# A change to a kernel

A Trainium2 kernel in raw Bass. Each change is traced through the code before it is run; then its result is given, and at the end why.

## The inputs

From the reference program:

~~~python
kernel_name = 'mk_flamingo_gated_d1_seqx_r4_173a1c'
~~~

The reference program's inputs, by name, type and shape:

~~~text
x: float32 [2, 1024, 256]
ctx_1024: float32 [2, 154, 256]
mask_BxS2_bf1: bool [2, 154]
g_xattn: float32 [1]
g_ffn: float32 [1]
L0_xattn_Wq: float32 [256, 256]
L0_xattn_bq: float32 [256]
L0_xattn_Wk: float32 [256, 256]
L0_xattn_bk: float32 [256]
L0_xattn_Wv: float32 [256, 256]
L0_xattn_bv: float32 [256]
L0_xattn_Wo: float32 [256, 256]
L0_xattn_bo: float32 [256]
L0_ffn_Wg: float32 [256, 8]
L0_ffn_W1: float32 [8, 256, 1024]
L0_ffn_b1: float32 [8, 1024]
L0_ffn_W2: float32 [8, 1024, 256]
L0_ffn_b2: float32 [8, 256]
~~~

## The kernel

This version passes the check below. Parts that the changes do not touch are left out, as marked.

~~~python
from contextlib import ExitStack
import concourse.bass as bass
import numpy as np
from concourse import mybir
P = 128
F32, F16, I32, U8 = mybir.dt.float32, mybir.dt.float16, mybir.dt.int32, mybir.dt.uint8
ALU = mybir.AluOpType
ACT = mybir.ActivationFunctionType
AX_X = mybir.AxisListType.X
N_HEADS = 16
TOP_K = 2
EPS = 1e-5
RSQRT_MAGIC = 0x5F3759DF
MASKED = -10000.0
TILES_PER_UNIT = 2
def build(nc, x, ctx, mask, g_xattn, g_ffn, wq, bq, wk, bk, wv, bv, wo, bo, wg, w1, b1, w2, b2, out):
    B, L, D = x.shape
    S = ctx.shape[1]
    E = wg.shape[1]
    F = w1.shape[2]
    N = B * L
    T = N // P
    HD = D // N_HEADS
    VC = 32
    KC = D // P
    NPAIR = N_HEADS // 2
    UT = TILES_PER_UNIT * P
    U = N // UT
    UNITS_PER_BATCH = L // UT
    S2 = S - P
    SP = P + 32
    FC = F // P
    NT = (N * TOP_K + E * (P - 1)) // P
    TAB = (NT + 7) // 8 * 8
    W_CHUNK = 1024
    W_SCALE = 64.0
    PLACES = 8
    LEAD, LAST_LEAD = 3, 2
    CATCH_UP = 2 * NT - 10
    EXPERTS_PER_LOAD = 8
    assert D == 256 and HD == 16 and 0 < S2 <= 32 and E == 8
    ROW_ONE = 96
    ROW_MAX = 97
    ROWS = ROW_MAX + N_HEADS
    SCORE_SCALE = 1.0 / float(np.sqrt(HD))
    MASK_ADDEND = MASKED / SCORE_SCALE
    x_t = x.rearrange("b l d -> (b l) d").rearrange("(t p) d -> p t d", p=P)
    out_t = out[0:N, :].rearrange("(t p) d -> p t d", p=P)
    xn2_dram = nc.dram_tensor("xn2_scratch", [N, D + E], F32).ap()
    xn2_t = xn2_dram.rearrange("(t p) d -> p t d", p=P)
    es = ExitStack()
    with es:
        def sb(name, shape, dt=F32):
            return es.enter_context(nc.sbuf_tensor(name, shape, dt))
        def sem(name):
            return es.enter_context(nc.semaphore(name))
# ... lines 57 to 90 left out
        with ExitStack() as es_tail:
# ... lines 92 to 97 left out
            stats, mv = sb("stats", [P, 2, 6]), sb("mv", [P, 2, 2])
            var, rstd = sb("var", [P, 2]), sb("rstd", [P, 2])
            recip = sb("recip", [P, 2, N_HEADS])
            with ExitStack() as es_attn:
                es = es_attn
                qst_spare = sb("qst2", [P, NPAIR, UT], F16)
                qh, ql = sb("qh", [P, KC, UT], F16), sb("ql", [P, KC, UT], F16)
                xn = sb("xn", [P, 2, D])
                xnT = xn
                kst = sb("kst", [P, B, NPAIR, 2, SP], F16)
                kst_late.append(sb("kst_late1", [P, NPAIR, 2 * (SP - P)], F16))
                v_a.append(sb("v_a1", [P, N_HEADS, VC]))
                v_b.append(sb("v_b1", [P, 4, 4, VC]))
                qst = [sb(f"qst{i}", [P, NPAIR, UT], F16) for i in range(2)] + [qst_spare]
                mv1, rstd1 = sb("mv1", [P, T, 2]), sb("rstd1", [P, T])
                rowmax, negmax = sb("rowmax", [P, 2 * N_HEADS]), sb("negmax", [P, 2 * N_HEADS])
                negmaxT = sb("negmaxT", [2 * N_HEADS, P], F16)
                probs = sb("probs", [P, 3, 2, UT])
            with ExitStack() as es_route:
                es = es_route
                ahead = sb("ahead", [P, T, E, E], F16)
                sig, gate_rows, rank = sb("sig", [P, T, E]), sb("gate_rows", [P, T, E]), sb("rank", [P, T, E])
                chosen16, chosen = sb("chosen16", [P, T * E], F16), sb("chosen", [P, TOP_K, T, E])
                sb("first_ranks_end", [P, 8192 - 2048 - 3 * 512 - 256 - 1024], U8)
                at_place, tab_rhs = sb("at_place", [P, TOP_K * T, P], F16), sb("tab_rhs", [P, TOP_K * T, TAB], F16)
                before, ones = sb("before", [P, P], F16), sb("ones", [P, P], F16)
                iota_slot, iota_tile = sb("iota_slot", [P, P], F16), sb("iota_tile", [P, TAB], F16)
                token_no, spare_row = sb("token_no", [P, TOP_K * T]), sb("spare_row", [P, 1])
                picked = sb("picked", [P, TOP_K, T, E])
                n_int, n_tiles, tile_end, tile_base, no_add = (sb("n_int", [P, E], I32), sb("n_tiles", [P, E]), sb("tile_end", [P, E]),
                                                                sb("tile_base", [P, E]), sb("no_add", [P, E]))
# ... lines 129 to 143 left out
        bank = [es.enter_context(nc.psum_tensor(f"bank{i}", [P, 512], F32)) for i in range(8)]
        XT_BANKS, Y_BANKS, H_BANKS = bank[4:6], bank[6:8], bank[0:4]
        K_BANKS, V_BANKS = bank[6:8], (bank[3], bank[2])
        S2_BANKS, PV_BANKS, A_BANK, Q_BANK, S1_BANKS = bank[0:2], bank[2:4], bank[4], bank[5], bank[6:8]
        x_loaded = [sem(f"x_loaded{u}") for u in range(U)]
        ctx_loaded, mask_loaded, kq_bias_loaded, bias_loaded = (sem(n) for n in ("ctx_loaded", "mask_loaded", "kq_bias_loaded", "bias_loaded"))
        wk_loaded, wq_loaded, wv_loaded, wo_loaded = (sem(f"{n}_loaded") for n in ("wk", "wq", "wv", "wo"))
        kst_zeroed, ident_zeroed, consts_made, select_made = sem("kst_zeroed"), sem("ident_zeroed"), sem("consts_made"), sem("select_made")
        mask_row_made, mask_row_landed, tanh_made = sem("mask_row_made"), sem("mask_row_landed"), sem("tanh_made")
        ctx_turned, ctxT0_made, ctxT1_made = sem("ctx_turned"), sem("ctxT0_made"), sem("ctxT1_made")
        w_turned, wT_made, b1_turned, b1_made = sem("w_turned"), sem("wT_made"), sem("b1_turned"), sem("b1_made")
        kv_filled, kv_made, mask_made = sem("kv_filled"), sem("kv_made"), sem("mask_made")
        kst_sp_landed, kst_pool_landed = sem("kst_sp_landed"), sem("kst_pool_landed")
        v_made, ctx_late_made, kst_late_made = sem("v_made"), sem("ctx_late_made"), sem("kst_late_made")
        bo_gated = sem("bo_gated")
        dve_step = sem("dve_step")
        ln1_done, x_biased = sem("ln1_done"), sem("x_biased")
        moments1_made, var1_made, rstd1_made = sem("moments1_made"), sem("var1_made"), sem("rstd1_made")
        neg_half_made, v_zeroed = sem("neg_half_made"), sem("v_zeroed")
        moments_made, var_made, rstd_made = sem("moments_made"), sem("var_made"), sem("rstd_made")
        pv_evac = sem("pv_evac")
        a_filled, a_evac, q_filled, q_high, q_free = sem("a_filled"), sem("a_evac"), sem("q_filled"), sem("q_high"), sem("q_free")
        qst_landed = [sem(f"qst_landed{i}") for i in range(3)]
        max_landed = [sem(f"max_landed{i}") for i in range(3)]
        s1_filled, rowmax_done, negmax_done = sem("s1_filled"), sem("rowmax_done"), sem("negmax_done")
        s2_filled, exp_done, pv_done = sem("s2_filled"), sem("exp_done"), sem("pv_done")
        x2_done, ln2_done = sem("x2_done"), sem("ln2_done")
        xn2_stored = sem("xn2_stored")
        consts2_made = sem("consts2_made")
        w_staged, w_used, w_ready = [sem("w_staged0"), sem("w_staged1")], sem("w_used"), sem("w_ready")
        w_high, w_setup_ready = sem("w_high"), sem("w_setup_ready")
        chosen_made, ranked, rhs_made, tab_filled = sem("chosen_made"), sem("ranked"), sem("rhs_made"), sem("tab_filled")
        places_found, squares_made, first_marked, second_marked, late_marked = (sem(n) for n in (
# ... lines 177 to 185 left out
        h_used, y_made, scattered = sem("h_used"), sem("y_made"), sem("scattered")
        def x_unit(u):
            return X_early[:, 2 * u:2 * u + 2, :] if u < 2 else X_late[:, 2 * u - 4:2 * u - 2, :]
        ITEMS = NPAIR + 2
        FRAMES = range(U + 2)
        def live(u):
            return 0 <= u < U
        A_USES = [("xT", 0), ("xT", 1), ("xT", 2), ("maxT", 0)]
        A_USES += [(k, u + d) for u in FRAMES for k, d in (("xn2T", -2), ("outT", -1), ("attnT", -1), ("maxT", 1), ("xT", 3)) if live(u + d) and (k, u + d) != ("outT", U - 1)]
        Q_USES = [("q", 0), ("q", 1), ("q", 2)]
        Q_USES += [(k, u + d) for u in FRAMES for k, d in (("logits", -2), ("outT", -1), ("wo", -1), ("q", 3)) if live(u + d) and (k, u + d) != ("outT", U - 1)]
        a_nth = {use: n + 1 for n, use in enumerate(A_USES)}
        q_nth = {use: n + 1 for n, use in enumerate(Q_USES)}
        EARLY, NEXT, LATE = slice(0, T - 4), slice(T - 4, T - 2), slice(T - 2, T)
        LAST_TURN = bank[6:8]
        TAB_BANK = bank[6]
        QST_PER_USE, MAX_PER_USE = 12 * 16, 2 * 16
        KST_SP, KST_POOL = 16 * 8, 16 * 16
        def item_heads(i):
            return ("pair", i - 1 - i // 5) if i % 5 else ("late", i // 5)
        chunks = [(w1[e, k * P:(k + 1) * P, :], *(W1[:, v, e, k * F * 2:(k + 1) * F * 2].bitcast(F16) for v in range(2)))
                  for e in range(E) for k in range(KC)]
# ... lines 208 to 210 left out
        SETUP_CHUNKS = 4
        W_SLOTS = {u: ((0, 3, 7), (0, 3, 6, 8))[u % 2] if 0 < u < U else (3, 5, 8) if u == 0 else () for u in FRAMES}
# ... lines 213 to 215 left out
        FIRST_NORMS = [(0,), (1, 2, 3)] + [(u,) for u in range(4, U)]
        first_norm_of = {u: n + 1 for n, units in enumerate(FIRST_NORMS) for u in units}
        def max_items(u, i):
            return [(u + 1, NPAIR + 2 * i + k) for k in range(2)] if i < 4 else [(u + 2, 2 * (i - 6) + k) for k in range(2)] if i >= 6 else []
        def stack_keys(engine, grp, src, rs, landed):
            for r in rs:
                row = 32 * grp + 16 * (r % 2)
                engine.dma_start(kst[row:row + 16, :, r // 2:NPAIR:4, r % 2, 0:S],
                                 src[16 * r:16 * r + 16, :, :, :].rearrange("p b c s -> p (b c) s")).then_inc(landed, 16)
        def send_query_high(engine, v, groups=(0, 2)):
            for grp in groups:
                for r in range(4):
                    engine.dma_start(qst[v % 3][32 * grp:32 * grp + 32, r:NPAIR:4, :],
                                     qh[32 * r:32 * r + 32, :, :]).then_inc(qst_landed[v % 3], 16)
        def send_query_low(engine, v):
            for r in range(4):
                engine.dma_start(qst[v % 3][32:64, r:NPAIR:4, :],
                                 ql[32 * r:32 * r + 32, :, :]).then_inc(qst_landed[v % 3], 16)
        block = es.enter_context(nc.Block())
        @block.sync
        def _(sp):
            sp.dma_start(ctx_a[:, :, :], ctx[:, 0:P, :].rearrange("b s d -> s b d")).then_inc(ctx_loaded, 16)
            sp.dma_start(ctx_b[:, :, :], ctx[:, P:S, :].rearrange("b s d -> s b d")).then_inc(ctx_loaded, 16)
            sp.dma_start(x_unit(0), x_t[:, 0:2, :]).then_inc(x_loaded[0], 16)
            for n, w, loaded in ((0, wq, wq_loaded), (2, wv, wv_loaded), (3, wo, wo_loaded)):
                sp.dma_start(W_nat[:, n, :, :], w.rearrange("(c p) d -> p c d", p=P)).then_inc(loaded, 16)
            for u in range(1, 4):
                sp.dma_start(x_unit(u), x_t[:, 2 * u:2 * u + 2, :]).then_inc(x_loaded[u], 16)
            sp.wait_ge(kst_zeroed, 2)
            sp.wait_ge(kv_made, 2 * KC - 1)
# ... lines 246 to 253 left out
            for u in range(4, U):
                sp.dma_start(x_unit(u), x_t[:, 2 * u:2 * u + 2, :]).then_inc(x_loaded[u], 16)
            def send_maxima(v):
                sp.wait_ge(a_evac, a_nth["maxT", v])
                for j in range(2):
                    sp.dma_start(qst[v % 3][ROW_MAX:ROWS, :, j * P:(j + 1) * P],
                                 negmaxT[16 * j:16 * j + 16, :].unsqueeze(1).broadcast_to([16, NPAIR, P])
                                 ).then_inc(max_landed[v % 3], 16)
            def send_query(v):
                sp.wait_ge(q_high, v + 1)
                if v >= 3:
                    sp.wait_ge(s2_filled, ITEMS * (v - 2))
                send_query_high(sp, v)
                sp.wait_ge(q_free, q_nth["q", v])
                send_query_low(sp, v)
            send_query(1)
            send_maxima(0)
            send_query(2)
            for u in FRAMES:
# ... lines 273 to 277 left out
                if live(u - 1):
                    v = u - 1
                    sp.wait_ge(ln2_done, v + 1)
                    sp.dma_start(xn2_t[:, 2 * v:2 * v + 2, 0:D], xn2[:, :, :]).then_inc(xn2_stored, 16)
                    sp.dma_start(out_t[:, 2 * v:2 * v + 2, :], x_unit(v)).then_inc(x2_stored, 16)
                    if v == 0:
                        sp.dma_start(out[N:N + P, :], X_early[:, 0, :]).then_inc(x2_stored, 16)
# ... lines 285 to 290 left out
            sp.wait_ge(scattered, 16 * NT)
        @block.gpsimd
        def _(pool):
            nc.gpsimd.memset(ident[:, :], 0.0).then_inc(ident_zeroed, 1)
            nc.gpsimd.memset(pad_mask[:, :], 1.0).then_inc(ident_zeroed, 1)
            pool.wait_ge(ident_zeroed, 2)
            nc.gpsimd.affine_select(out=ident[:, :], in_=ident[:, :], compare_op=ALU.not_equal, fill=1.0, base=0,
                                    pattern=[[-1, P]], channel_multiplier=1).then_inc(consts_made, 1)
            for j in range(4):
                pool.wait_ge(consts_made, j + 1)
                part = pad_mask[32 * j:32 * j + 32, :]
                nc.gpsimd.affine_select(out=part, in_=part, compare_op=ALU.is_ge, fill=0.0, base=S2 - 1,
                                        pattern=[[0, 1]], channel_multiplier=-1).then_inc(consts_made, 1)
            pool.wait_ge(consts_made, 5)
            for b in range(B):
                nc.gpsimd.memset(kst[:, b, :, :, :].bitcast(F32), 0.0).then_inc(kst_zeroed, 1)
            pool.wait_ge(kst_zeroed, B)
            two_ones = float(np.array([1.0, 1.0], np.float16).view(np.float32)[0])
            for b in range(B):
                sel = kst[ROW_ONE:ROW_ONE + 32, b, :, :, 0:S].bitcast(F32).rearrange("p n a s -> p (n a) s")
                nc.gpsimd.affine_select(out=sel, in_=sel, compare_op=ALU.not_equal, fill=two_ones, base=-1,
                                        pattern=[[-1, N_HEADS], [0, S // 2]], channel_multiplier=1).then_inc(select_made, 1)
            pool.wait_ge(select_made, B)
            nc.gpsimd.memset(neg_half[:, :], -0.5).then_inc(neg_half_made, 1)
            for b in range(B):
                nc.gpsimd.memset(v_b[b][:, :, :, :], 0.0).then_inc(v_zeroed, 1)
                nc.gpsimd.memset(v_a[b][:, :, :], 0.0).then_inc(v_zeroed, 1)
            def first_rstd(n):
                units = FIRST_NORMS[n]
                tiles = slice(2 * units[0], 2 * units[-1] + 2)
                pool.wait_ge(moments1_made, n + 1)
                nc.gpsimd.tensor_scalar(var1[:, tiles], mv1[:, tiles, 1], EPS, None, ALU.add).then_inc(var1_made, 1)
                pool.wait_ge(var1_made, n + 1)
                nc.gpsimd.tensor_tensor(rstd1[:, tiles], var1[:, tiles], neg_half[:, 0:2 * len(units)], ALU.pow).then_inc(rstd1_made, 1)
            pool.wait_ge(neg_half_made, 1)
            first_rstd(0)
            def load(n):
                src = chunks[n][0]
                dst = W_stage[n % 2][:, :]
                if len(src.shape) == 3:
                    dst = dst.rearrange("p (c d) -> p c d", c=4)
                pool.dma_start(dst, src).then_inc(w_staged[n % 2], 16)
            pool.wait_ge(x_loaded[0], 16)
            load(0)
            pool.wait_ge(kst_zeroed, 2)
            pool.wait_ge(kv_made, 2 * KC - 1)
            stack_keys(pool, 1, kh, range(8), kst_pool_landed)
            first_rstd(1)
            pool.wait_ge(kv_made, 2 * KC)
            stack_keys(pool, 2, kl, range(8), kst_pool_landed)
            load(1)
            pool.wait_ge(select_made, B)
            def second_rstd(v):
                pool.wait_ge(moments_made, v + 1)
                nc.gpsimd.tensor_scalar(var[:, :], mv[:, :, 1], EPS, None, ALU.add).then_inc(var_made, 1)
                pool.wait_ge(var_made, v + 1)
                nc.gpsimd.tensor_tensor(rstd[:, :], var[:, :], neg_half[:, 0:2], ALU.pow).then_inc(rstd_made, 1)
            for n, (_, high, low) in enumerate(chunks):
                if n >= SETUP_CHUNKS:
                    u, i = w_steps[n - SETUP_CHUNKS]
                    if i == W_SLOTS[u][1] and u + 4 < U:
                        first_rstd(u + 2)
                    if i == next(j for j in W_SLOTS[u] if j >= 6) and u >= 1:
                        second_rstd(u - 1)
                if n in bias_at:
                    u = bias_at[n]
                    pool.wait_ge(bo_gated, 1)
                    pool.wait_ge(ln1_done, u + 1)
                    nc.gpsimd.tensor_tensor(x_unit(u), x_unit(u),
                                            bias_o[:, :].unsqueeze(1).broadcast_to([P, 2, D]), ALU.add).then_inc(x_biased, 1)
                if n < SETUP_CHUNKS:
                    pool.wait_ge(w_high, n + 1)
                    nc.gpsimd.tensor_tensor(low, W_stage[n % 2][:, :], high, ALU.subtract).then_inc(w_setup_ready, 1)
                if n + 2 < len(chunks):
                    if n < SETUP_CHUNKS:
                        pool.wait_ge(w_setup_ready, n + 1)
                    else:
                        pool.wait_ge(w_ready, n + 1 - SETUP_CHUNKS)
                    load(n + 2)
            pool.wait_ge(pv_done, ITEMS * U)
            nc.gpsimd.memset(ones[:, :], 1.0).then_inc(consts2_made, 1)
            nc.gpsimd.memset(before[:, :], 1.0).then_inc(consts2_made, 1)
            pool.wait_ge(consts2_made, 2)
            nc.gpsimd.affine_select(out=before[:, :], in_=before[:, :], compare_op=ALU.is_gt, fill=0.0, base=0,
                                    pattern=[[1, P]], channel_multiplier=-1).then_inc(consts2_made, 1)
            exact = dict(allow_small_or_imprecise_dtypes=True)
            nc.gpsimd.iota(iota_slot[:, :], pattern=[[1, P]], base=0, channel_multiplier=0, **exact).then_inc(consts2_made, 1)
            nc.gpsimd.iota(iota_tile[:, :], pattern=[[1, TAB]], base=0, channel_multiplier=0, **exact).then_inc(consts2_made, 1)
            nc.gpsimd.iota(token_no[:, :], pattern=[[0, TOP_K], [P, T]], base=1, channel_multiplier=1, **exact).then_inc(consts2_made, 1)
            nc.gpsimd.iota(spare_row[:, :], pattern=[[0, 1]], base=N + 1, channel_multiplier=1, **exact).then_inc(consts2_made, 1)
            second_rstd(U - 1)
            def gather(t):
                if t >= 3:
                    pool.wait_ge(xt_filled, t - 2)
                    pool.wait_ge(gate_weighed, t - 2)
                nc.gpsimd.indirect_dma_start(out=xg[t % 3][:, :], out_offset=None, in_=xn2_dram,
                                             in_offset=bass.IndirectOffsetOnAxis(ap=gather_tab[:, t:t + 1], axis=0)
                                             ).then_inc(gathered[t % 3], 16)
            def scatter(t):
                pool.wait_ge(y_made, t + 1)
                if t >= 1:
                    pool.wait_ge(scattered, 16 * t)
                nc.gpsimd.indirect_dma_start(out=out, out_offset=bass.IndirectOffsetOnAxis(ap=scatter_tab[:, t:t + 1], axis=0),
                                             in_=y_sb[t % 3][:, :], in_offset=None, compute_op=ALU.add).then_inc(scattered, 16)
            pool.wait_ge(xn2_stored, 16 * U)
            pool.wait_ge(gates_stored, 16 * 3)
# ... lines 397 to 407 left out
        BIAS_DMAS = 6
        @block.scalar
        def _(act):
            act.dma_start(W_nat[:, 1, :, :], wk.rearrange("(c p) d -> p c d", p=P)).then_inc(wk_loaded, 16)
            act.dma_start(mask_u8[:, :], mask.rearrange("b s -> (b s)").partition_broadcast(P)).then_inc(mask_loaded, 16)
            with nc.allow_non_contiguous_dma(reason="bias columns"):
                act.dma_start(bias_k[:, :], bk.rearrange("(c p) -> p c", p=P)).then_inc(kq_bias_loaded, 16)
                act.dma_start(bias_q[:, :], bq.rearrange("(c p) -> p c", p=P)).then_inc(kq_bias_loaded, 16)
            def weights_high(n):
                if n == E * KC:
                    act.wait_ge(x2_stored, 16 * 3)
                    pass
                act.wait_ge(w_staged[n % 2], 16 * (n // 2 + 1))
                ins = nc.scalar.activation(chunks[n][1], W_stage[n % 2][:, :], ACT.Copy, scale=W_SCALE)
                if n < SETUP_CHUNKS:
                    ins = nc.scalar.activation(W_stage[n % 2][:, :], W_stage[n % 2][:, :], ACT.Copy, scale=W_SCALE)
                ins.then_inc(w_high, 1)
            def evacuate_values(v, n):
                act.wait_ge(pv_done, ITEMS * v + 5 * (n + 1))
                if v >= 1:
                    act.wait_ge(q_filled, q_nth["outT", v - 1])
                nc.scalar.activation(outT[:, n, :], PV_BANKS[n][:, :], ACT.Copy).then_inc(pv_evac, 1)
            def evacuate_x(v):
                act.wait_ge(a_filled, a_nth["xT", v])
                if v >= 1:
                    act.wait_ge(q_filled, q_nth["q", v - 1])
                nc.scalar.activation(xnT[:, :, :].rearrange("p c t -> p (c t)"), A_BANK[:, :], ACT.Copy).then_inc(a_evac, 1)
            def query_high(v):
                act.wait_ge(q_filled, q_nth["q", v])
                if v >= 1:
                    act.wait_ge(qst_landed[(v - 1) % 3], QST_PER_USE * ((v - 1) // 3 + 1))
                for c in range(KC):
                    ins = nc.scalar.activation(qh[:, c, :], Q_BANK[:, c * UT:(c + 1) * UT], ACT.Identity, bias=bias_q[:, c:c + 1])
                ins.then_inc(q_high, 1)
            def evacuate_maxima(v):
                act.wait_ge(a_filled, a_nth["maxT", v])
                if v >= 1:
                    act.wait_ge(max_landed[(v - 1) % 3], MAX_PER_USE * ((v - 1) // 3 + 1))
                nc.scalar.activation(negmaxT[:, :], A_BANK[0:2 * N_HEADS, 0:P], ACT.Copy).then_inc(a_evac, 1)
            def clip_rows(tiles):
                for t in tiles:
                    n = T + t
                    ins = nc.scalar.activation(at_place[:, n, :], at_place[:, n, :], ACT.Relu, scale=token_neg[:, n:n + 1], bias=token_no[:, n:n + 1])
                return ins
            act.wait_ge(ctx_turned, 1)
# ... lines 453 to 495 left out
            for u in FRAMES:
                for i in range(ITEMS):
                    if live(u):
# ... lines 499 to 502 left out
                        nc.scalar.activation(probs[:, g % 3, :, :].rearrange("p a t -> p (a t)"), S2_BANKS[g % 2][:, :],
                                             ACT.Exp, scale=SCORE_SCALE).then_inc(exp_done, 1)
                    if u == 0 and i == 1:
                        weights_high(3)
                    if i == 0 and live(u - 1):
                        evacuate_values(u - 1, 1)
                    if i == 0 and live(u - 2):
                        v = u - 2
                        act.wait_ge(a_filled, a_nth["xn2T", v])
                        act.wait_ge(q_filled, q_nth["wo", v])
                        nc.scalar.activation(xn2T[:, :, :, :].rearrange("p j c t -> p (j c t)"), A_BANK[:, :], ACT.Copy).then_inc(a_evac, 1)
                    if i == 1 and live(u - 2):
                        v = u - 2
                        act.wait_ge(q_filled, q_nth["logits", v])
                        nc.scalar.activation(Z[:, 2 * v:2 * v + 2, :].rearrange("p j e -> p (j e)"), Q_BANK[:, 0:2 * E],
                                             ACT.Exp, scale=-1.0).then_inc(q_free, 1)
                    if i == 4 and live(u - 1):
                        v = u - 1
                        act.wait_ge(a_filled, a_nth["attnT", v])
                        if v >= 1:
                            act.wait_ge(q_filled, q_nth["logits", v - 1])
                        nc.scalar.activation(attnT[:, :, :, :].rearrange("p j c t -> p (j c t)"), A_BANK[:, :], ACT.Copy).then_inc(a_evac, 1)
                    if u == U and i == 5:
                        act.wait_ge(places_found, 1)
                        for t in range(EARLY.start, EARLY.stop):
                            ins = nc.scalar.activation(at_place[:, T + t, :], iota_slot[:, :], ACT.Square, bias=place_neg[:, 1, t:t + 1])
                        ins.then_inc(squares_made, 1)
                        act.wait_ge(squares_made, 1)
                        clip_rows(range(EARLY.start, EARLY.stop // 2))
                    if u == U + 1 and i == 2:
                        clip_rows(range(EARLY.stop // 2, EARLY.stop)).then_inc(second_marked, 1)
                    if i == 5 and live(u + 1):
# ... lines 535 to 543 left out
            def to_high(t):
                act.wait_ge(xt_filled, t + 1)
                if t >= 3:
                    act.wait_ge(h_filled, 2 * (t - 2))
                nc.scalar.activation(xh[t % 3][:, :], XT_BANKS[t % 2][:, 0:KC * P], ACT.Copy).then_inc(xh_made, 1)
            act_expert = [act.alloc_register(f"act_expert{t}") for t in range(TAB)]
            def load_experts(t):
                act.reg_load(act_expert[t:t + EXPERTS_PER_LOAD], expert_col[0:1, t:t + EXPERTS_PER_LOAD])
            def gelu(s):
# ... lines 553 to 561 left out
                for m in range(FC // 2):
                    ins = nc.scalar.activation(h32[s % 4][:, m * P:(m + 1) * P], H_BANKS[s % 4][:, m * P:(m + 1) * P],
                                               ACT.Gelu_apprx_tanh, scale=1.0 / W_SCALE, bias=biases[m])
                ins.then_inc(gelu_done, 1)
            act.wait_ge(experts_made, 1)
# ... lines 567 to 575 left out
        def _(dve):
            steps = [0]
            def step(ins):
                steps[0] += 1
                ins.then_inc(dve_step, 1)
                dve.wait_ge(dve_step, steps[0])
# ... lines 582 to 585 left out
            def row_moments(src, stats, mv):
                for j in range(2 * len(src)):
                    ins = nc.vector.bn_stats(stats[:, j, :], src[j // 2][:, j % 2, :])
                step(ins)
                for j in range(2 * len(src)):
                    ins = nc.vector.bn_aggr(mv[:, j, :], stats[:, j, :])
                return ins
            def normalise(dst, src, mv, rstd):
                for j in range(2):
                    ins = nc.vector.tensor_scalar(dst[:, j, :], src[:, j, :], mv[:, j, 0:1], rstd[:, j:j + 1], ALU.subtract, ALU.mult)
                return ins
            def layernorm1(v):
                if v >= 1:
                    dve.wait_ge(q_filled, q_nth["q", v - 1])
                dve.wait_ge(rstd1_made, first_norm_of[v])
                normalise(xn, x_unit(v), mv1[:, 2 * v:2 * v + 2, :], rstd1[:, 2 * v:2 * v + 2]).then_inc(ln1_done, 1)
            def weigh_values(j, src, attn=attn):
                values = src[:, :].rearrange("p (h c) -> p h c", c=VC)
                step(nc.vector.reciprocal(recip[:, j, :].unsqueeze(2), values[:, :, HD:HD + 1]))
                return nc.vector.tensor_tensor(attn[:, j, :].rearrange("p (h d) -> p h d", h=N_HEADS), values[:, :, 0:HD],
                                               recip[:, j, :].unsqueeze(2).broadcast_to([P, N_HEADS, HD]), ALU.mult)
            def first_moments(n):
                units = FIRST_NORMS[n]
                for u in units:
                    dve.wait_ge(x_loaded[u], 16)
                tiles = slice(2 * units[0], 2 * units[-1] + 2)
                row_moments([x_unit(u) for u in units], stats1[:, tiles, :], mv1[:, tiles, :]).then_inc(moments1_made, 1)
            def query_low(v):
                dve.wait_ge(q_high, v + 1)
                if v >= 1:
                    dve.wait_ge(qst_landed[(v - 1) % 3], QST_PER_USE * ((v - 1) // 3 + 1))
                for c in range(KC):
                    ins = nc.vector.scalar_tensor_tensor(out=ql[:, c, :], in0=Q_BANK[:, c * UT:(c + 1) * UT], scalar=bias_q[:, c:c + 1],
                                                         in1=qh[:, c, :], op0=ALU.add, op1=ALU.subtract)
                ins.then_inc(q_free, 1)
            def reduce_maxima(v, n):
                g = 2 * NPAIR * v + n
                dve.wait_ge(s1_filled, g + 1)
                nc.vector.reduce_max(rowmax[:, 2 * n:2 * n + 2],
                                     S1_BANKS[g % 2][:, 0:2 * S].rearrange("p (a s) -> p a s", a=2),
                                     AX_X).then_inc(rowmax_done, 1)
            def negate_maxima(v):
                dve.wait_ge(rowmax_done, 2 * NPAIR * (v + 1))
                if v >= 1:
                    dve.wait_ge(a_filled, a_nth["maxT", v - 1])
                nc.vector.tensor_scalar(negmax[:, :], rowmax[:, :], -1.0, None, ALU.mult).then_inc(negmax_done, 1)
            def rank_experts(tiles):
                n = tiles.stop - tiles.start
# ... lines 634 to 642 left out
                nc.vector.tensor_scalar(chosen16[:, E * tiles.start:E * tiles.stop], rank[:, tiles, :].rearrange("p t e -> p (t e)"),
                                        float(TOP_K), None, ALU.is_lt).then_inc(chosen_made, 1)
                nc.vector.tensor_scalar(gate_rows[:, tiles, :], sig[:, tiles, :], tanh_g[:, 1:2], 1.0 / W_SCALE, ALU.mult, ALU.mult).then_inc(gates_made, 1)
                for j in range(TOP_K):
                    ins = nc.vector.tensor_scalar(chosen[:, j, tiles, :], rank[:, tiles, :], float(j), None, ALU.is_equal)
# ... lines 648 to 667 left out
            def mark_tokens(j, tiles):
                for t in range(tiles.start, tiles.stop):
                    n = j * T + t
                    ins = nc.vector.tensor_scalar(at_place[:, n, :], iota_slot[:, :], place_f[:, j, t:t + 1], token_no[:, n:n + 1],
                                                  ALU.is_equal, ALU.mult)
                return ins
            def weights_low(n):
                if n == E * KC:
                    dve.wait_ge(kst_late_made, 1)
                if n == len(chunks) - 4:
                    dve.wait_ge(pv_done, ITEMS * UNITS_PER_BATCH)
                dve.wait_ge(w_high, n + 1)
                _, high, low = chunks[n]
                nc.vector.scalar_tensor_tensor(out=low, in0=W_stage[n % 2][:, :], scalar=W_SCALE, in1=high,
                                               op0=ALU.mult, op1=ALU.subtract).then_inc(w_ready, 1)
            dve.wait_ge(ctx_turned, 2)
            nc.vector.tensor_copy(ctxT[:, :, 1, 0:S], bank[1][:, 0:KC * SP].rearrange("p (c s) -> p c s", c=KC)[:, :, 0:S]).then_inc(ctxT1_made, 1)
# ... lines 685 to 697 left out
            row = slice(ROW_ONE, ROW_ONE + 1)
            nc.vector.tensor_scalar(mask_h[row, :], mask_f[row, :], -MASK_ADDEND, MASK_ADDEND, ALU.mult, ALU.add).then_inc(mask_row_made, 1)
            first_moments(1)
            query_low(0)
# ... lines 702 to 710 left out
            dve.wait_ge(bias_loaded, 16 * BIAS_DMAS)
            step(nc.vector.tensor_scalar(bias_v_pad[:, :], bias_v[:, :], pad_mask[:, 0:1], None, ALU.mult))
            dve.wait_ge(kv_filled, 3)
            for b in range(B):
# ... lines 715 to 718 left out
            for b in range(B):
                for j in range(4):
                    rows = slice(32 * j, 32 * j + 32)
                    ins = nc.vector.scalar_tensor_tensor(
# ... lines 723 to 725 left out
                        in1=bias_v_pad[rows, :].rearrange("p (q j d) -> p q j d", q=4, j=4)[:, :, j, :],
                        op0=ALU.mult, op1=ALU.add)
            ins.then_inc(v_made, 1)
            for n in range(2 * NPAIR):
                if n == 2:
                    layernorm1(2)
                if n == 4:
                    query_low(1)
                reduce_maxima(0, n)
            negate_maxima(0)
            dve.wait_ge(tanh_made, 1)
            nc.vector.tensor_scalar(bias_o[:, :], bias_o[:, :], tanh_g[:, 0:1], None, ALU.mult).then_inc(bo_gated, 1)
            query_low(2)
            for n in range(NPAIR):
                reduce_maxima(1, n)
            for u in FRAMES:
                for i in range(ITEMS):
# ... lines 743 to 746 left out
                        first_moments(u + 2)
                    if i == 3 and live(u + 1):
                        negate_maxima(u + 1)
                    if i == 3 and live(u - 1):
                        v = u - 1
                        if v >= 1:
                            dve.wait_ge(xn2_stored, 16 * v)
                        if v < U - 1:
                            dve.wait_ge(a_filled, a_nth["outT", v])
                            weigh_values(0, A_BANK).then_inc(a_evac, 1)
                            dve.wait_ge(q_filled, q_nth["outT", v])
                            weigh_values(1, Q_BANK).then_inc(q_free, 1)
                        for j in range(2 if v == U - 1 else 0):
                            dve.wait_ge(last_turned, j + 1)
                            weigh_values(j, LAST_TURN[j], xn).then_inc(last_weighed, 1)
                    if i == 4 and live(u + 3):
                        layernorm1(u + 3)
                    if i == 5 and live(u - 1):
                        v = u - 1
                        dve.wait_ge(q_filled, q_nth["wo", v])
                        dve.wait_ge(x_biased, v + 1)
                        unit = x_unit(v).rearrange("p j d -> p (j d)")
                        nc.vector.scalar_tensor_tensor(out=unit, in0=Q_BANK[:, :], scalar=tanh_g[:, 0:1], in1=unit,
                                                       op0=ALU.mult, op1=ALU.add).then_inc(q_free, 1)
                        dve.wait_ge(q_free, q_nth["wo", v])
                        row_moments([x_unit(v)], stats, mv).then_inc(moments_made, 1)
                    if i == 7 and live(u - 1):
                        v = u - 1
                        dve.wait_ge(rstd_made, v + 1)
                        dve.wait_ge(a_filled, a_nth["attnT", v])
                        normalise(xn2, x_unit(v), mv, rstd).then_inc(ln2_done, 1)
                    if i == 8 and live(u + 3):
                        query_low(u + 3)
# ... lines 780 to 786 left out
                    if u == U - 1 and i == 4:
                        dve.wait_ge(q_free, q_nth["logits", U - 3])
                        rank_experts(EARLY)
                    if u == U and i == 4:
                        dve.wait_ge(pv_done, ITEMS * U)
                        nc.vector.memset(no_add[:, :], 0.0)
                        dve.wait_ge(consts2_made, 7)
                        nc.vector.tensor_scalar(token_neg[:, :], token_no[:, :], -1.0, None, ALU.mult)
                        dve.wait_ge(q_free, q_nth["logits", U - 2])
                        rank_experts(NEXT)
                        dve.wait_ge(ranked, 1)
# ... lines 798 to 808 left out
            dve.wait_ge(ranked, 3)
            step(nc.vector.tensor_scalar(n_int[:, :], bank[1][:, 0:E], float(P - 1), None, ALU.add))
            step(nc.vector.tensor_scalar(n_int[:, :], n_int[:, :], 7, None, ALU.logical_shift_right))
            step(nc.vector.tensor_copy(n_tiles[:, :], n_int[:, :]))
            step(nc.vector.tensor_tensor_scan(out=tile_end[:, :], data0=n_tiles[:, :], data1=no_add[:, :], initial=0.0, op0=ALU.add, op1=ALU.add))
            step(nc.vector.tensor_tensor(tile_base[:, :], tile_end[:, :], n_tiles[:, :], ALU.subtract))
            find_places(LATE)
            step(nc.vector.tensor_tensor(picked[:, :, :, :].rearrange("p k t e -> p (k t) e"), chosen[:, :, :, :].rearrange("p k t e -> p (k t) e"),
                                         tile_base[:, :].unsqueeze(1).broadcast_to([P, TOP_K * T, E]), ALU.mult))
            step(nc.vector.reduce_sum(base_f[:, :, :].rearrange("p k t -> p (k t)"), picked[:, :, :, :].rearrange("p k t e -> p (k t) e"), AX_X))
            step(nc.vector.tensor_tensor(tile_f[:, :, :], local_f[:, :, :], base_f[:, :, :], ALU.add))
# ... lines 820 to 830 left out
            step(nc.vector.reduce_sum(expert_f[:, :], past[0:1, :, :], AX_X))
            nc.vector.tensor_scalar(expert_col[:, :], expert_f[:, :], float(E - 1), None, ALU.min).then_inc(experts_made, 1)
            nc.vector.tensor_tensor(expert_hot[:, :, :], begun[:, :, :], past[:, :, :], ALU.subtract)
            nc.vector.tensor_scalar(empty[:, :], TAB_BANK[:, 0:TAB], 0.0, None, ALU.is_equal)
            step(nc.vector.tensor_scalar(token_m1[:, :], TAB_BANK[:, 0:TAB], -1.0, None, ALU.add))
            nc.vector.scalar_tensor_tensor(out=scatter_tab[:, :], in0=empty[:, :], scalar=spare_row[:, 0:1], in1=token_m1[:, :],
                                           op0=ALU.mult, op1=ALU.add).then_inc(scatter_made, 1)
            def to_low(t):
                dve.wait_ge(xh_made, t + 1)
                if t >= 3:
                    dve.wait_ge(gate_picked, t - 2)
                nc.vector.tensor_tensor(xl[t % 3][:, :], XT_BANKS[t % 2][:, 0:KC * P], xh[t % 3][:, :], ALU.subtract).then_inc(xl_made, 1)
                nc.vector.tensor_tensor(gate_sel[t % 3][:, :], xg[t % 3][:, D:D + E], expert_hot[:, t, :], ALU.mult).then_inc(gate_weighed, 1)
                dve.wait_ge(gate_weighed, t + 1)
                nc.vector.reduce_sum(gate_tab[:, t:t + 1], gate_sel[t % 3][:, :], AX_X).then_inc(gate_picked, 1)
            def split_h(s):
                dve.wait_ge(gelu_done, s + 1)
                if s >= 4:
                    dve.wait_ge(h_used, s - 3)
                nc.vector.tensor_copy(hh[s % 4][:, :], h32[s % 4][:, :]).then_inc(hh_made, 1)
                dve.wait_ge(hh_made, s + 1)
                nc.vector.tensor_tensor(hl[s % 4][:, :], h32[s % 4][:, :], hh[s % 4][:, :], ALU.subtract).then_inc(hl_made, 1)
            dve_expert = [dve.alloc_register(f"dve_expert{t}") for t in range(TAB)]
            def load_experts(t):
                dve.reg_load(dve_expert[t:t + EXPERTS_PER_LOAD], expert_col[0:1, t:t + EXPERTS_PER_LOAD])
            def weigh_y(t):
                e = dve.snap(dve_expert[t], min_val=0, max_val=E - 1)
                row = b2_rows[:, bass.ds(e, 1), :].rearrange("p o d -> p (o d)")
                dve.lower_ap(row)
                dve.wait_ge(h_used, 2 * t + 2)
                dve.wait_ge(gate_picked, t + 1)
                if t >= 3:
                    dve.wait_ge(scattered, 16 * (t - 2))
                nc.vector.scalar_tensor_tensor(out=y_sb[t % 3][:, :], in0=row, scalar=W_SCALE, in1=Y_BANKS[t % 2][:, 0:D],
                                               op0=ALU.mult, op1=ALU.add).then_inc(y_biased, 1)
                dve.wait_ge(y_biased, t + 1)
                nc.vector.tensor_scalar(y_sb[t % 3][:, :], y_sb[t % 3][:, :], gate_tab[:, t:t + 1], None, ALU.mult).then_inc(y_made, 1)
            dve.wait_ge(experts_made, 1)
            load_experts(0)
# ... lines 870 to 885 left out
        def _(pe):
# ... lines 887 to 893 left out
            def turn_weights(which, dst):
                for c in range(KC):
                    for o in range(KC):
                        ins = nc.tensor.transpose(dst[:, c * D + o * P:c * D + (o + 1) * P], W_nat[:, which, o, c * P:(c + 1) * P], ident[:, :])
                ins.then_inc(w_turned, 1)
# ... lines 899 to 910 left out
            def a_use(kind, v):
                n = a_nth[kind, v]
                if n >= 2:
                    pe.wait_ge(a_evac, n - 1)
            def q_use(kind, v):
                n = q_nth[kind, v]
                if n >= 2:
                    pe.wait_ge(q_free, n - 1)
            def softmax_v(g):
# ... lines 920 to 927 left out
                for a in range(2):
                    rhs = probs[:, g % 3, a, :]
                    if kind == "pair":
                        q, j = divmod(2 * n + a, 4)
                        dst, lhs = PV_BANKS[q // 2][VC * j:VC * (j + 1), q % 2 * UT:(q % 2 + 1) * UT], v_a[b][:, 2 * n + a, :]
                    else:
                        dst, lhs = PV_BANKS[n][:, a * UT:(a + 1) * UT], v_b[b][:, 2 * n + a, :, :].rearrange("p j c -> p (j c)")
                    ins = nc.tensor.matmul(dst, lhs, rhs, start=(i % 5 == 0 and a == 0), stop=(i % 5 == 4), skip_group_check=True)
# ... lines 936 to 942 left out
                    if v == 0:
                        pe.wait_ge(kst_sp_landed, KST_SP)
                        pe.wait_ge(kst_pool_landed, KST_POOL)
                        pe.wait_ge(mask_row_landed, 16 * B)
                        pe.wait_ge(kv_made, 2 * KC)
                if g >= 2:
                    pe.wait_ge(rowmax_done, g - 1)
                nc.tensor.matmul(S1_BANKS[g % 2][:, 0:2 * S].rearrange("p (a s) -> p a s", a=2), qst[v % 3][0:ROW_MAX, p, j * P:(j + 1) * P],
                                 kst[0:ROW_MAX, b, p, :, 0:S], start=True, stop=True).then_inc(s1_filled, 1)
            def turn_values(j, dst):
                for q in range(4):
                    ins = nc.tensor.transpose(dst[:, q * P:(q + 1) * P], outT[:, q // 2, q % 2 * UT + j * P:q % 2 * UT + (j + 1) * P], ident[:, :])
                return ins
            def turn_x(v):
                a_use("xT", v)
                pe.wait_ge(ln1_done, v + 1)
                for c in range(KC):
                    for j in range(2):
                        ins = nc.tensor.transpose(A_BANK[:, c * UT + j * P:c * UT + (j + 1) * P], xn[:, j, c * P:(c + 1) * P], ident[:, :])
                ins.then_inc(a_filled, 1)
            def query_part(v, c):
                if c == 0:
                    q_use("q", v)
                    pe.wait_ge(a_evac, a_nth["xT", v])
                for k in range(KC):
                    ins = nc.tensor.matmul(Q_BANK[:, c * UT:(c + 1) * UT], WT_qo[:, 0, k, c * P:(c + 1) * P], xnT[:, k, :], start=(k == 0), stop=(k == KC - 1))
                if c == KC - 1:
                    ins.then_inc(q_filled, 1)
            def query(v):
                for c in range(KC):
                    query_part(v, c)
            def turn_maxima(v):
                a_use("maxT", v)
                pe.wait_ge(negmax_done, v + 1)
                nc.tensor.transpose(A_BANK[0:2 * N_HEADS, 0:P], negmax[:, :], ident[:, :]).then_inc(a_filled, 1)
            def count_places(tiles, first=False, last=False):
                a, b = tiles.start, tiles.stop
                group = dict(start=False, stop=False, skip_group_check=True)
                if first:
                    nc.tensor.matmul(bank[0][:, 0:b * E], before[:, :], chosen16[:, 0:b * E], start=True, stop=False, skip_group_check=True)
                    for t in (NEXT.start, LATE.start):
                        nc.tensor.matmul(bank[2][:, t * E:(t + 2) * E], before[:, :], chosen16[:, LATE.start * E:T * E], start=True, stop=False, skip_group_check=True)
                else:
                    nc.tensor.matmul(bank[2][:, a * E:b * E], before[:, :], chosen16[:, a * E:b * E], **group)
                for j in range(1, T - a):
# ... lines 988 to 1026 left out
            for u in FRAMES:
                for i in range(ITEMS):
# ... lines 1029 to 1073 left out
                    if i == 1 and live(u - 2):
# ... lines 1075 to 1077 left out
                        for j in range(2):
                            for c in range(KC):
                                ins = nc.tensor.matmul(Q_BANK[:, j * E:(j + 1) * E], xn2T[:, j, c, :], wg_sb[:, c, :], start=(c == 0), stop=(c == KC - 1))
                        ins.then_inc(q_filled, 1)
                    if i == 2 and u < U and live(u - 1):
                        v = u - 1
# ... lines 1084 to 1086 left out
                        q_use("outT", v)
                        turn_values(1, Q_BANK).then_inc(q_filled, 1)
                    if i == 4 and live(u - 1):
                        v = u - 1
                        a_use("attnT", v)
                        if v < U - 1:
                            pe.wait_ge(q_free, q_nth["outT", v])
                        else:
                            pe.wait_ge(last_weighed, 2)
# ... lines 1096 to 1105 left out
                    if i == 5 and live(u - 1):
# ... lines 1107 to 1109 left out
                        for j in range(2):
                            for c in range(KC):
                                ins = nc.tensor.matmul(Q_BANK[:, j * D:(j + 1) * D], attnT[:, j, c, :], WT_qo[:, 1, c, :], start=(c == 0), stop=(c == KC - 1))
                        ins.then_inc(q_filled, 1)
                    if i == 5 and live(u + 1):
                        turn_maxima(u + 1)
# ... lines 1116 to 1135 left out
            def turn(t):
                pe.wait_ge(gathered[t % 3], 16 * (t // 3 + 1))
                if t >= 2:
                    pe.wait_ge(xl_made, t - 1)
                for c in range(KC):
                    ins = nc.tensor.transpose(XT_BANKS[t % 2][:, c * P:(c + 1) * P], xg[t % 3][:, c * P:(c + 1) * P], ident[:, :])
                ins.then_inc(xt_filled, 1)
            pe_expert = [pe.alloc_register(f"pe_expert{t}") for t in range(TAB)]
            def load_experts(t):
                pe.reg_load(pe_expert[t:t + EXPERTS_PER_LOAD], expert_col[0:1, t:t + EXPERTS_PER_LOAD])
            def w1_at(e, m):
                aps = [W1[:, v, bass.ds(e, 1), (c * F + m * P) * 2:(c * F + (m + 1) * P) * 2].bitcast(F16).rearrange("p o f -> p (o f)")
                       for c in range(KC) for v in range(2)]
                for ap in aps:
                    pe.lower_ap(ap, for_matmul_weights=True)
                return aps
            def w2_at(e, m):
                both = [W2[:, v, bass.ds(e, 1), m * D * 2:(m + 1) * D * 2].bitcast(F16).rearrange("p o d -> p (o d)") for v in range(2)]
                for ap in both:
                    pe.lower_ap(ap)
                return both
# ... lines 1157 to 1190 left out
            def second_half(h):
                for m in range(FC // 2 * (h % 2), FC // 2 * (h % 2 + 1)):
                    layer2(h // 2, m, w2_at(expert[h // 2], m))
# ... lines 1194 to 1216 left out
_INS = ["x", "ctx_1024", "mask_BxS2_bf1", "g_xattn", "g_ffn", "L0_xattn_Wq", "L0_xattn_bq", "L0_xattn_Wk", "L0_xattn_bk",
        "L0_xattn_Wv", "L0_xattn_bv", "L0_xattn_Wo", "L0_xattn_bo", "L0_ffn_Wg", "L0_ffn_W1", "L0_ffn_b1", "L0_ffn_W2", "L0_ffn_b2"]
def kernel(**inputs):
# ... lines 1220 to 1225 left out
    for name in _INS:
# ... lines 1227 to 1230 left out
        args.append(nc.dram_tensor(f"in_{name}", a.shape, _mybir.dt.from_np(a.dtype), kind="ExternalInput").ap())
    B, L, D = inputs["x"].shape
    args.append(nc.dram_tensor("out_rows", (B * L + P, D), _mybir.dt.float32, kind="ExternalOutput").ap())
# ... lines 1234 to 1237 left out
~~~

## The check

Each version is built for the chip and then run in the instruction-level simulator with its race detector on. The run must end, and the outputs must be finite and agree with the reference within bounds. A version can fail by a data race, a semaphore race, a deadlock, NaN or inf, wrong values, a read of memory that it has not written, or a refusal by the build. The simulator fills memory that was never written with NaN and refuses most reads of bytes that still belong to an earlier tile.

## Change 1, to the kernel above

~~~diff
--- before.py
+++ after.py
@@ -110,6 +110,7 @@
                 v_b.append(sb("v_b1", [P, 4, 4, VC]))
                 qst = [sb(f"qst{i}", [P, NPAIR, UT], F16) for i in range(2)] + [qst_spare]
                 mv1, rstd1 = sb("mv1", [P, T, 2]), sb("rstd1", [P, T])
+                mean_neg, shift1 = sb("mean_neg", [P, T]), sb("shift1", [P, T])
                 rowmax, negmax = sb("rowmax", [P, 2 * N_HEADS]), sb("negmax", [P, 2 * N_HEADS])
                 negmaxT = sb("negmaxT", [2 * N_HEADS, P], F16)
                 probs = sb("probs", [P, 3, 2, UT])
@@ -158,6 +159,7 @@
         bo_gated = sem("bo_gated")
         dve_step = sem("dve_step")
         ln1_done, x_biased = sem("ln1_done"), sem("x_biased")
+        mean_negated, shift1_made, ln1_late_done = sem("mean_negated"), sem("shift1_made"), sem("ln1_late_done")
         moments1_made, var1_made, rstd1_made = sem("moments1_made"), sem("var1_made"), sem("rstd1_made")
         neg_half_made, v_zeroed = sem("neg_half_made"), sem("v_zeroed")
         moments_made, var_made, rstd_made = sem("moments_made"), sem("var_made"), sem("rstd_made")
@@ -320,8 +322,14 @@
                 tiles = slice(2 * units[0], 2 * units[-1] + 2)
                 pool.wait_ge(moments1_made, n + 1)
                 nc.gpsimd.tensor_scalar(var1[:, tiles], mv1[:, tiles, 1], EPS, None, ALU.add).then_inc(var1_made, 1)
+                if units[0] >= 3:
+                    nc.gpsimd.tensor_scalar(mean_neg[:, tiles], mv1[:, tiles, 0], -1.0, None, ALU.mult).then_inc(mean_negated, 1)
                 pool.wait_ge(var1_made, n + 1)
                 nc.gpsimd.tensor_tensor(rstd1[:, tiles], var1[:, tiles], neg_half[:, 0:2 * len(units)], ALU.pow).then_inc(rstd1_made, 1)
+                if units[0] >= 3:
+                    pool.wait_ge(rstd1_made, n + 1)
+                    pool.wait_ge(mean_negated, sum(m[0] >= 3 for m in FIRST_NORMS[:n + 1]))
+                    nc.gpsimd.tensor_tensor(shift1[:, tiles], mean_neg[:, tiles], rstd1[:, tiles], ALU.mult).then_inc(shift1_made, 1)
             pool.wait_ge(neg_half_made, 1)
             first_rstd(0)
             def load(n):
@@ -355,7 +363,10 @@
                 if n in bias_at:
                     u = bias_at[n]
                     pool.wait_ge(bo_gated, 1)
-                    pool.wait_ge(ln1_done, u + 1)
+                    if u < 3:
+                        pool.wait_ge(ln1_done, u + 1)
+                    else:
+                        pool.wait_ge(ln1_late_done, u - 2)
                     nc.gpsimd.tensor_tensor(x_unit(u), x_unit(u),
                                             bias_o[:, :].unsqueeze(1).broadcast_to([P, 2, D]), ALU.add).then_inc(x_biased, 1)
                 if n < SETUP_CHUNKS:
@@ -422,6 +433,13 @@
                 if n < SETUP_CHUNKS:
                     ins = nc.scalar.activation(W_stage[n % 2][:, :], W_stage[n % 2][:, :], ACT.Copy, scale=W_SCALE)
                 ins.then_inc(w_high, 1)
+            def first_norm(v):
+                act.wait_ge(q_filled, q_nth["q", v - 1])
+                act.wait_ge(shift1_made, sum(m[0] >= 3 for m in FIRST_NORMS[:first_norm_of[v]]))
+                for j in range(2):
+                    t = 2 * v + j
+                    ins = nc.scalar.activation(xn[:, j, :], x_unit(v)[:, j, :], ACT.Identity, scale=rstd1[:, t:t + 1], bias=shift1[:, t:t + 1])
+                ins.then_inc(ln1_late_done, 1)
             def evacuate_values(v, n):
                 act.wait_ge(pv_done, ITEMS * v + 5 * (n + 1))
                 if v >= 1:
@@ -516,6 +534,8 @@
                         act.wait_ge(q_filled, q_nth["logits", v])
                         nc.scalar.activation(Z[:, 2 * v:2 * v + 2, :].rearrange("p j e -> p (j e)"), Q_BANK[:, 0:2 * E],
                                              ACT.Exp, scale=-1.0).then_inc(q_free, 1)
+                    if i == 2 and live(u + 3):
+                        first_norm(u + 3)
                     if i == 4 and live(u - 1):
                         v = u - 1
                         act.wait_ge(a_filled, a_nth["attnT", v])
@@ -759,8 +779,6 @@
                         for j in range(2 if v == U - 1 else 0):
                             dve.wait_ge(last_turned, j + 1)
                             weigh_values(j, LAST_TURN[j], xn).then_inc(last_weighed, 1)
-                    if i == 4 and live(u + 3):
-                        layernorm1(u + 3)
                     if i == 5 and live(u - 1):
                         v = u - 1
                         dve.wait_ge(q_filled, q_nth["wo", v])
@@ -955,7 +973,10 @@
                 return ins
             def turn_x(v):
                 a_use("xT", v)
-                pe.wait_ge(ln1_done, v + 1)
+                if v < 3:
+                    pe.wait_ge(ln1_done, v + 1)
+                else:
+                    pe.wait_ge(ln1_late_done, v - 2)
                 for c in range(KC):
                     for j in range(2):
                         ins = nc.tensor.transpose(A_BANK[:, c * UT + j * P:c * UT + (j + 1) * P], xn[:, j, c * P:(c + 1) * P], ident[:, :])
~~~

### Trace

1. The diff, hunk by hunk.
 - Allocations: `mean_neg` and `shift1`, `[P, T]` F32 in SBUF, after `rstd1`.
 - Semaphores: `mean_negated`, `shift1_made`, `ln1_late_done`.
 - Pool `first_rstd`: when `units[0] >= 3`, writes `mean_neg[:, tiles]`, then `shift1[:, tiles]`.
 - Pool bias add: for `u >= 3`, waits on `ln1_late_done` at `u - 2`.
 - Scalar `first_norm(v)`: reads `x_unit(v)`, `rstd1`, `shift1`; writes `xn`.
 - Scalar frame loop: calls `first_norm(u + 3)` at `i == 2`.
 - Vector frame loop: drops `layernorm1(u + 3)` at `i == 4`.
 - Tensor `turn_x`: for `v >= 3`, waits on `ln1_late_done` at `v - 2`.

2. Sizes. The padding `8192 - 2048 - 3 * 512 - 256 - 1024` matches `ahead` at T*64*2 = 2048, so T = 16; `sig` at 16*8*4 = 512 agrees. With two tiles per unit, U = 8. The lists are `FIRST_NORMS = [(0,), (1, 2, 3), (4,), (5,), (6,), (7,)]`, and `first_norm_of[3] = 2`, `first_norm_of[4] = 3`, `first_norm_of[7] = 6`.

3. Allocation. Each new tensor takes 64 bytes per partition, so growth is 128 bytes; the total cannot be formed from the printed lines. They sit after `qst_spare`, `qh`, `ql` and `xn` (4096 + 1024 + 1024 + 2048 = 8192), so the region that the early ranking overlays does not move. Later overlays of the routing stage follow `pv_done` at `ITEMS * U` on the printed Pool and Vector lines. No fault appears here.

4. Who writes `shift1`, and for which tiles? The Pool takes the groups by number.
 - n = 0: units (0,), `units[0]` is 0, so no write.
 - n = 1: units (1, 2, 3), tiles 2 to 7, `units[0]` is 1, so `if units[0] >= 3` is false. Neither `mean_neg` nor `shift1` is written, and neither semaphore rises.
 - n = 2: unit 4, tiles 8 and 9, written; `shift1_made` reaches 1.
 - n = 5: unit 7, tiles 14 and 15, written; `shift1_made` reaches 4.
 The written columns of `shift1` are therefore 8 to 15.

5. Who reads it? `if i == 2 and live(u + 3): first_norm(u + 3)` runs for u = 0 to 4, so for units 3 to 7.
 - First trip, v = 3: the wait is `act.wait_ge(shift1_made, sum(m[0] >= 3 for m in FIRST_NORMS[:2]))`. The members are (0,) and (1, 2, 3), with first elements 0 and 1, so the threshold is 0 and the wait is met at once. The activations use t = 6 and t = 7, with `bias=shift1[:, 6:7]` and `bias=shift1[:, 7:8]`.
 - Middle trip, v = 5: `FIRST_NORMS[:4]` gives 2; columns 10 and 11 were written by the group n = 3.
 - Last trip, v = 7: `FIRST_NORMS[:6]` gives 4; columns 14 and 15 were written.
 Can anything else supply columns 6 and 7? The sole printed writer under that name is the Pool line of step 4, and no group writes those columns. Unit 3 is normalised on the Scalar engine but its group starts at unit 1, so the test on `units[0]` excludes it. The read happens on every schedule, in frame 0.

6. What does the read return? The allocation is new, and the printed tensors that may overlay it belong to the routing stage, filled after the attention. An earlier overlay by a set-up buffer cannot be excluded because allocation lines are left out; in that case the bytes would be another tensor's, which is still a read of data that does not belong to `shift1`. Otherwise the bytes are the never-written fill. The Trainium skill's ScalarE page states that ACTIVATE computes `func(scale * in + bias)`, so a NaN bias, if the read were let through, would make every element of unit 3's `xn` NaN.

7. Is `rstd1[:, 6:8]` ordered before that read, given the empty wait? The other wait is `q_filled` at `q_nth["q", 2]`. The query of unit 2 follows `turn_x(2)`, which waits for `ln1_done` at 3; that comes from `layernorm1(2)`, which waits for `rstd1_made` at `first_norm_of[2]` = 2. The chain covers the n = 1 write, and through `moments1_made` the load of `x_unit(3)`. No race exists there.

8. Overwrite of `xn`. `first_norm(v)` waits until the query of v - 1 is filled, which is the last Tensor read of `xnT`, the same tensor. The Scalar engine's own earlier `evacuate_x` wrote it before that query. `turn_x(v)` for v = 3 waits for `ln1_late_done` at 1, for v = 7 at 5; five calls make five increments. The order holds.

9. Pool ordering. `mean_neg` and `rstd1` are both waited on before the product: for n = 2, `rstd1_made` at 3 and `mean_negated` at 1; for n = 5, at 6 and 4. Counts agree. The bias add at u = 3 waits for `ln1_late_done` at 1, so ACT's read of `x_unit(3)` precedes it.

10. Could the earlier place, `i == 2` rather than `i == 4`, close a cycle? For frame 1, `first_norm(4)` needs `first_rstd(2)`, which the Pool runs at `W_SLOTS[0][1]` = 5 of frame 0 with `u + 4 = 4 < 8`. The chunk before it was at slot 3 of frame 0. For frame 4, `first_norm(7)` needs `first_rstd(5)`, from frame 3. Each is a frame ahead. For frame 0 the query of unit 2 is completed by `query_low(2)` before the Vector frames. Nothing printed turns this into a wait cycle. Removing the Vector block takes away its `q_filled` and `rstd1_made` waits, whose effect on `xn` and `rstd1` the Scalar waits replace, directly or through `shift1_made`.

11. Operands. Scale and bias are `[P, 1]` F32 columns, which the Trainium skill's ScalarE page lists as legal per-partition pointers; the Pool operands are all in SBUF. No refusal follows from the printed lines.

12. Weighing. The certain fault is the read of `shift1[:, 6:8]` in frame 0, behind a wait of threshold 0, with no writer at all. NaN downstream would be its consequence if the read were let through. No race or deadlock was found ahead of it. The forecast is a failure by a read of never-written memory.

Verdict before the run: it reads memory that it has not written, or goes out of bounds (chance of passing: 3 in 100).

### Result

The version read memory that it had not written, or went out of bounds.

~~~text
RuntimeError: Attempt to read data for sbuf tensor shift1 (id: 71) accessed memory that's uninitialized
~~~

## Trying a fix

Steps 4 and 5 found it: the uninitialized `shift1` read is unit 3's bias, columns 6 and 7. Its group (1, 2, 3) fails the `units[0] >= 3` test. The group's last unit must decide, in both Pool branches and both counts, so the empty wait becomes 1.

~~~diff
--- before.py
+++ after.py
@@ -323,11 +323,11 @@
                 pool.wait_ge(moments1_made, n + 1)
                 nc.gpsimd.tensor_scalar(var1[:, tiles], mv1[:, tiles, 1], EPS, None, ALU.add).then_inc(var1_made, 1)
-                if units[0] >= 3:
+                if units[-1] >= 3:
                     nc.gpsimd.tensor_scalar(mean_neg[:, tiles], mv1[:, tiles, 0], -1.0, None, ALU.mult).then_inc(mean_negated, 1)
                 pool.wait_ge(var1_made, n + 1)
                 nc.gpsimd.tensor_tensor(rstd1[:, tiles], var1[:, tiles], neg_half[:, 0:2 * len(units)], ALU.pow).then_inc(rstd1_made, 1)
-                if units[0] >= 3:
+                if units[-1] >= 3:
                     pool.wait_ge(rstd1_made, n + 1)
-                    pool.wait_ge(mean_negated, sum(m[0] >= 3 for m in FIRST_NORMS[:n + 1]))
+                    pool.wait_ge(mean_negated, sum(m[-1] >= 3 for m in FIRST_NORMS[:n + 1]))
                     nc.gpsimd.tensor_tensor(shift1[:, tiles], mean_neg[:, tiles], rstd1[:, tiles], ALU.mult).then_inc(shift1_made, 1)
             pool.wait_ge(neg_half_made, 1)
@@ -436,5 +436,5 @@
             def first_norm(v):
                 act.wait_ge(q_filled, q_nth["q", v - 1])
-                act.wait_ge(shift1_made, sum(m[0] >= 3 for m in FIRST_NORMS[:first_norm_of[v]]))
+                act.wait_ge(shift1_made, sum(m[-1] >= 3 for m in FIRST_NORMS[:first_norm_of[v]]))
                 for j in range(2):
                     t = 2 * v + j
~~~

Group n = 1 now writes columns 2 to 7, and unit 3 waits for `shift1_made` at 1. Units 4 to 7 wait for 2 to 5, matching five Pool increments; `mean_negated` counts alike. No tensor grows. The early write beside `rstd1` could meet a set-up overlay in left-out lines, but `rstd1` is already written at that time. A fault hidden behind the NaN read, likely in left-out Scalar order, remains the smaller risk. Chance of passing: 88 in 100.

The patched version passed the check.

The run confirms that the patched version ends with right values in the simulator; it was not run on a chip. The patch cures the fault: the missing columns are written, and the wait now counts that write. Nothing of the change is given up, though `shift1` columns 2 to 5, for units 1 and 2, are written without a printed reader. The feared overlay in left-out lines raised no fault. No hunk was tested alone.

## Why change 1 failed

The deciding rule, write before read, comes from the code and the message. Before the change, `layernorm1` took, besides the rows of the unit, only `mv1` and `rstd1`, which are made for every group, and waited for `rstd1_made` at `first_norm_of[v]`. A chip would be harmed: whatever the two unwritten columns hold is added to unit 3's rows (not run).

The trace in hindsight. Steps 4 and 5 decided it, and they hold: the written columns are 8 to 15, the first trip reads 6 and 7, and the threshold there is 0.

Step 6 left open whether the bytes might belong to an earlier buffer, because allocation lines are left out; the message says uninitialized, which settles that. The total space in step 3, and step 10's remark that nothing printed closes a cycle, rested partly on left-out lines. The patched version, which keeps the allocations and the place at `i == 2`, ended its run in the simulator. The trace named no second fault, and the run showed none.

To carry over. When work done per unit takes an operand made per group, list the units that consume it and check that the group's condition holds for each of them. A wait threshold counted by the same condition can come out as 0 and hide the missing write.
